# Closing phase of the last batch: order of wide products, bias additions and row-block stores

A Trainium2 kernel in Tile, reviewed for correctness before it was run.

## The reference

~~~python
import numpy as np
import jax
import jax.numpy as jnp
def _softmax(x, axis=-1):
    return jax.nn.softmax(x, axis=axis)
def _gelu(x):
    return jax.nn.gelu(x, approximate=True)
def _silu(x):
    return jax.nn.silu(x)
def _sigmoid(x):
    return jax.nn.sigmoid(x)
def _layernorm(x, axis=-1, eps=1e-05):
    m = jnp.mean(x, axis=axis, keepdims=True)
    v = jnp.var(x, axis=axis, keepdims=True)
    return (x - m) / jnp.sqrt(v + eps)
def _scatter_add(tgt, idx, src, axis=0):
    return tgt.at[idx].add(src)
def _segment_sum(src, seg, n):
    return jax.ops.segment_sum(src, seg, n)
kernel_name = 'mk_adaln_ffn_d1_seqx_r2_a36507'
def setup_inputs(seed: int=0):
    np.random.seed(seed)
    _w = jnp.asarray
    def _rec_inputs():
        import jax
        import jax.numpy as jnp
        _rk = jax.random.key(seed)
        x = -0.000125 + 0.9999 * jax.random.normal(jax.random.fold_in(_rk, 1), (4, 1024, 1024), jnp.float32)
        _lenS = 1024 - jax.random.randint(jax.random.fold_in(_rk, 7), (4,), 0, max(1, 1024 // 4) + 1, jnp.int32)
        _lenS2 = 1024 - jax.random.randint(jax.random.fold_in(_rk, 8), (4,), 0, max(1, 1024 // 4) + 1, jnp.int32)
        fside_BxSxS_0 = -1.52775e-05 + 0.999936 * jax.random.normal(jax.random.fold_in(_rk, 11), (4, 1024, 1024), jnp.float32)
        cond_512 = -5.03954e-05 + 1.00559 * jax.random.normal(jax.random.fold_in(_rk, 12), (4, 256), jnp.float32)
        return (x, fside_BxSxS_0, cond_512)
    x, fside_BxSxS_0, cond_512 = _rec_inputs()
    def _L0_cond_setup():
        import jax, jax.numpy as jnp
        from jax import lax
        import numpy as np
        B, T, C, TD = (8, 1024, 1024, 256)
        def _bi_wkv(r, k, v, w, u, time_emb):
            tf = jax.nn.sigmoid(jnp.sum(time_emb, axis=-1))[:, None, None]
            decay = jnp.exp(-jnp.exp(w.astype(jnp.float32)))[None, :] * (0.5 + 0.5 * tf[:, :, 0])
            kf = k.astype(jnp.float32)
            vf = v.astype(jnp.float32)
            ek = jnp.exp(jnp.minimum(kf, 30.0))
            ekv = ek * vf
            def step(carry, x):
                a, b = carry
                ekv_t, ek_t = x
                a = a * decay + ekv_t
                b = b * decay + ek_t
                return ((a, b), (a, b))
            ekv_t = jnp.swapaxes(ekv, 0, 1)
            ek_t = jnp.swapaxes(ek, 0, 1)
            init = (jnp.zeros_like(decay), jnp.zeros_like(decay))
            _, (nf, df) = lax.scan(step, init, (ekv_t, ek_t))
            _, (nb, db) = lax.scan(step, init, (ekv_t, ek_t), reverse=True)
            nf = jnp.swapaxes(nf, 0, 1)
            df = jnp.swapaxes(df, 0, 1)
            nb = jnp.swapaxes(nb, 0, 1)
            db = jnp.swapaxes(db, 0, 1)
            euk = jnp.exp(jnp.minimum(u.astype(jnp.float32)[None, None, :] + kf, 30.0))
            num = nf + nb - ekv + euk * vf
            den = df + db - ek + euk
            base = jax.nn.sigmoid(r.astype(jnp.float32)) * (num / jnp.maximum(den, 1e-08))
            out = base * (0.8 + 0.2 * tf)
            return out.astype(r.dtype)
        key = jax.random.key(seed)
        ks = jax.random.split(key, 6)
        return {'r': jax.random.normal(ks[0], (B, T, C), dtype=jnp.float32), 'k': jax.random.normal(ks[1], (B, T, C), dtype=jnp.float32), 'v': jax.random.normal(ks[2], (B, T, C), dtype=jnp.float32), 'w': jax.random.normal(ks[3], (C,), dtype=jnp.float32), 'u': jax.random.normal(ks[4], (C,), dtype=jnp.float32), 'time_emb': jax.random.normal(ks[5], (B, TD), dtype=jnp.float32)}
    _L0_cond_all = _L0_cond_setup()
    _L0_cond_in = {k: v for k, v in _L0_cond_all.items() if k in ('w', 'u')}
    del _L0_cond_all
    def _L0_ffn_setup():
        import jax, jax.numpy as jnp
        import numpy as np
        def binarize_weight(w):
            alpha = jnp.mean(jnp.abs(w), axis=tuple(range(1, w.ndim)), keepdims=True)
            bw = jnp.where(w >= 0, 1.0, -1.0) * alpha
            return jax.lax.stop_gradient(bw - w) + w
        key = jax.random.key(seed)
        k1, k2, k3 = jax.random.split(key, 3)
        in_features, out_features = (1024, 1024)
        x = jax.random.normal(k1, (8, 1024, in_features), dtype=jnp.float32)
        std = np.sqrt(2.0 / out_features).astype(np.float32)
        weight = jax.random.normal(k2, (out_features, in_features), dtype=jnp.float32) * std
        bias = jax.random.normal(k3, (out_features,), dtype=jnp.float32) * 0.01
        return {'x': x, 'weight': weight, 'bias': bias}
    _L0_ffn_all = _L0_ffn_setup()
    _L0_ffn_in = {k: v for k, v in _L0_ffn_all.items() if k in ('weight', 'bias')}
    del _L0_ffn_all
    return {'x': x, 'fside_BxSxS_0': fside_BxSxS_0, 'cond_512': cond_512, 'L0_cond_w': _L0_cond_in['w'], 'L0_cond_u': _L0_cond_in['u'], 'L0_ffn_weight': _L0_ffn_in['weight'], 'L0_ffn_bias': _L0_ffn_in['bias']}
def reference(x, fside_BxSxS_0, cond_512, L0_cond_w, L0_cond_u, L0_ffn_weight, L0_ffn_bias):
    import jax
    import jax.numpy as jnp
    def _L0_cond_ref(r, k, v, w, u, time_emb):
        import jax, jax.numpy as jnp
        from jax import lax
        import numpy as np
        B, T, C, TD = (8, 1024, 1024, 256)
        def _bi_wkv(r, k, v, w, u, time_emb):
            tf = jax.nn.sigmoid(jnp.sum(time_emb, axis=-1))[:, None, None]
            decay = jnp.exp(-jnp.exp(w.astype(jnp.float32)))[None, :] * (0.5 + 0.5 * tf[:, :, 0])
            kf = k.astype(jnp.float32)
            vf = v.astype(jnp.float32)
            ek = jnp.exp(jnp.minimum(kf, 30.0))
            ekv = ek * vf
            def step(carry, x):
                a, b = carry
                ekv_t, ek_t = x
                a = a * decay + ekv_t
                b = b * decay + ek_t
                return ((a, b), (a, b))
            ekv_t = jnp.swapaxes(ekv, 0, 1)
            ek_t = jnp.swapaxes(ek, 0, 1)
            init = (jnp.zeros_like(decay), jnp.zeros_like(decay))
            _, (nf, df) = lax.scan(step, init, (ekv_t, ek_t))
            _, (nb, db) = lax.scan(step, init, (ekv_t, ek_t), reverse=True)
            nf = jnp.swapaxes(nf, 0, 1)
            df = jnp.swapaxes(df, 0, 1)
            nb = jnp.swapaxes(nb, 0, 1)
            db = jnp.swapaxes(db, 0, 1)
            euk = jnp.exp(jnp.minimum(u.astype(jnp.float32)[None, None, :] + kf, 30.0))
            num = nf + nb - ekv + euk * vf
            den = df + db - ek + euk
            base = jax.nn.sigmoid(r.astype(jnp.float32)) * (num / jnp.maximum(den, 1e-08))
            out = base * (0.8 + 0.2 * tf)
            return out.astype(r.dtype)
        return _bi_wkv(r, k, v, w, u, time_emb)
    def _L0_ffn_ref(x, weight, bias):
        import jax, jax.numpy as jnp
        import numpy as np
        def binarize_weight(w):
            alpha = jnp.mean(jnp.abs(w), axis=tuple(range(1, w.ndim)), keepdims=True)
            bw = jnp.where(w >= 0, 1.0, -1.0) * alpha
            return jax.lax.stop_gradient(bw - w) + w
        bw = binarize_weight(weight)
        return jnp.einsum('bsi,oi->bso', x, bw) + bias
    x = x + _L0_ffn_ref(_L0_cond_ref(x, fside_BxSxS_0, fside_BxSxS_0, L0_cond_w, L0_cond_u, cond_512), L0_ffn_weight, L0_ffn_bias)
    return x
_drawn_inputs = setup_inputs
def setup_inputs(seed=0):
    import zlib
    import numpy as np
    out = dict(_drawn_inputs(seed))
    spreads = {}
    factors = {'L0_ffn_bias': 6.25}
    for name, (base, spread) in spreads.items():
        noise = np.random.default_rng([zlib.crc32(name.encode()), seed]).standard_normal(out[name].shape)
        drawn = base * np.exp(spread * noise) if base else spread * noise
        out[name] = jnp.asarray(drawn.astype(out[name].dtype))
    for name, factor in factors.items():
        out[name] = (out[name] * factor).astype(out[name].dtype)
    return out
~~~

## The kernel before

This version passed the check below.

~~~python
from contextlib import ExitStack
import math
import concourse.bass as bass
import concourse.tile as tile
from concourse import mybir
from concourse.masks import make_identity
from concourse._compat import with_exitstack
F32 = mybir.dt.float32
F32R = mybir.dt.float32r
AF = mybir.ActivationFunctionType
ALU = mybir.AluOpType
AX = mybir.AxisListType
E30 = math.exp(30.0)
G_MIN = 2.0**-40
F32_MAX = 3.4028234663852886e38
@with_exitstack
def kernel_body(
    ctx: ExitStack,
    tc: tile.TileContext,
    x: bass.AP,
    kv: bass.AP,
    time_emb: bass.AP,
    w: bass.AP,
    u: bass.AP,
    weight: bass.AP,
    bias: bass.AP,
    out: bass.AP,
):
    nc = tc.nc
    P = 128
    B, T, C = x.shape
    TD = time_emb.shape[1]
    NT = T // P
    NC = C // P
    H = 512
    NH = T // H
    PER = H // P
    const = ctx.enter_context(tc.tile_pool(name="const", bufs=1))
    gpool = ctx.enter_context(tc.tile_pool(name="gpool", bufs=3 * NC - 1))
    rows = ctx.enter_context(tc.tile_pool(name="rows", bufs=2))
    gate_rows = ctx.enter_context(tc.tile_pool(name="gate_rows", bufs=4))
    resid = ctx.enter_context(tc.tile_pool(name="resid", bufs=2))
    work = ctx.enter_context(tc.tile_pool(name="work", bufs=2))
    eu_pool = ctx.enter_context(tc.tile_pool(name="eu_pool", bufs=3))
    own = ctx.enter_context(tc.tile_pool(name="own", bufs=2))
    den_pool = ctx.enter_context(tc.tile_pool(name="den_pool", bufs=3))
    num_pool = ctx.enter_context(tc.tile_pool(name="num_pool", bufs=3))
    ps_c = ctx.enter_context(tc.tile_pool(name="ps_c", bufs=1, space=bass.MemoryType.PSUM))
    ps_k = ctx.enter_context(tc.tile_pool(name="ps_k", bufs=1, space=bass.MemoryType.PSUM))
    ps_g = ctx.enter_context(tc.tile_pool(name="ps_g", bufs=1, space=bass.MemoryType.PSUM))
    ps_o = ctx.enter_context(tc.tile_pool(name="ps_o", bufs=3, space=bass.MemoryType.PSUM))
    k_rows = {}
    sg_rows = {}
    x_res = {}
    x_pairs = {}
    k_ps = {}
    sg_ps = {}
    dens = {}
    nums = {}
    eus = {}
    euks = {}
    gated = {}
    inits = {}
    prods = {}
    z_sb = {}
    turned = {}
    w_rows = {}
    def log_exp_tables():
        nc.scalar.preload_act_table_set("natural_log_exp_and_others")
    def column_block(t, g):
        b, cc = divmod(g, NC)
        return t[b, :, cc * P : (cc + 1) * P].rearrange("(n p) c -> p n c", p=P)
    def load_k(g):
        t = rows.tile([P, NT, P], F32, tag="k_rows", name=f"k_rows_{g}")
        nc.sync.dma_start(out=t, in_=column_block(kv, g))
        k_rows[g] = t
    def load_gate(g):
        t = gate_rows.tile([P, NT, P], F32, tag="sg_rows", name=f"sg_rows_{g}")
        nc.sync.dma_start(out=t, in_=column_block(x, g))
        sg_rows[g] = t
    def act_gate(g):
        nc.scalar.activation(sg_rows[g], sg_rows[g], AF.Sigmoid)
    def group(q):
        b, r = divmod(q, NH * NC)
        h, oc = divmod(r, NC)
        return b, h, oc
    def pair_of(t, q):
        b, h, oc = group(q)
        return t[b, h * H : (h + 1) * H, oc * P : (oc + 2) * P].rearrange(
            "(n p) c -> p n c", p=P
        )
    def hold(q, t):
        x_pairs[q] = t
        x_res[q], x_res[q + 1] = t[:, :, :P], t[:, :, P:]
    def stage(q):
        t = resid.tile([P, PER, 2 * P], F32, tag="x_res", name=f"staged_{q}")
        hold(q, t)
    def store(q):
        nc.sync.dma_start(out=pair_of(out, q), in_=x_pairs[q])
    def add_x(b, n):
        rows = slice(2 * n * P, 2 * (n + 1) * P)
        nc.gpsimd.dma_start(
            out=out[b, rows, :], in_=x[b, rows, :], accum_op=ALU.add, max_dma_last_dim=8192
        )
    def column(tag, *shape):
        return const.tile([P, *shape], F32, tag=tag, name=tag)
    ident = column("ident", P)
    make_identity(nc, ident)
    setup = own.tile([P, T], F32, tag="euk", name="setup")
    ub_rows = setup[: 2 * NC, :P]
    w_channels = setup[:NC, H : H + P]
    ones = setup[:B, P : 2 * P]
    emb = setup[:B, 2 * P : 2 * P + TD]
    tf_col = const.tile([B, 1], F32, tag="tf_col", name="tf_col")
    tf_diag = const.tile([B, B], F32, tag="tf_diag", name="tf_diag")
    wub = column("wub", 3, NC)
    bias_col = wub[:, 2, :]
    half = column("half", B)
    neg_s = column("neg_s", B)
    ew = column("ew", NC)
    dec0 = column("dec0", NC)
    decay = column("decay", B, NC)
    gain = column("gain", B, NC)
    inv_g = column("inv_g", B, NC)
    ln_g = column("ln_g", B, NC)
    u_g = column("u_g", B, NC)
    top = column("top", B, NC)
    floor = column("floor", B, NC)
    bank = ps_c.tile([P, H], F32, tag="bank", name="bank")
    decay_ps = bank[:, : B * NC].rearrange("p (b n) -> p b n", n=NC)
    edge = column("edge", B, NC)
    def scalars_of_batches():
        nc.vector.memset(ones, 1.0)
        nc.vector.tensor_reduce(tf_col, emb, AX.X, ALU.add)
        nc.scalar.activation(tf_col, tf_col, AF.Exp, scale=-1.0)
        nc.vector.tensor_scalar(tf_col, tf_col, 1.0, F32_MAX, ALU.add, ALU.min)
        nc.vector.reciprocal(tf_col, tf_col)
        nc.vector.tensor_scalar(tf_diag, ident[:B, :B], tf_col, None, ALU.mult)
    def spread_tf():
        tf = ps_o.tile([P, B], F32, tag="po", name="tf")
        nc.tensor.matmul(tf, ones, tf_diag, start=True, stop=True)
        return tf
    def decay_of_channels(wub_ps):
        nc.tensor.transpose(wub_ps[:, :NC], w_channels, ident[:NC, :NC])
        nc.vector.tensor_copy(wub[:, 0, :], wub_ps[:, :NC])
        nc.scalar.activation(ew, wub[:, 0, :], AF.Exp)
        nc.scalar.activation(dec0, ew, AF.Exp, scale=-1.0)
    def others_of_channels(wub_ps):
        ub = wub_ps[:, NC : 3 * NC]
        nc.tensor.transpose(ub, ub_rows, ident[: 2 * NC, : 2 * NC])
        nc.scalar.copy(wub[:, 1:, :], ub.rearrange("p (i n) -> p i n", n=NC))
    def over_batches(t):
        return t.unsqueeze(1).to_broadcast([P, B, NC])
    def scalars_of_both(tf):
        nc.vector.tensor_scalar(half, tf, 0.5, 0.5, ALU.mult, ALU.add)
        nc.vector.tensor_mul(
            decay, over_batches(dec0), half.unsqueeze(2).to_broadcast([P, B, NC])
        )
        nc.vector.tensor_copy(decay_ps, decay)
        nc.gpsimd.tensor_scalar(gain, decay, -1.0, 1.0, ALU.mult, ALU.add)
        nc.gpsimd.tensor_scalar(edge, decay, 1.0, None, ALU.add)
        nc.gpsimd.tensor_mul(gain, gain, edge)
        nc.gpsimd.tensor_scalar(gain, gain, G_MIN, None, ALU.max)
    def scalars_of_own_terms():
        nc.scalar.activation(ln_g, gain, AF.Ln)
        nc.gpsimd.tensor_sub(u_g, over_batches(wub[:, 1, :]), ln_g)
        nc.vector.reciprocal(inv_g, gain)
        nc.gpsimd.tensor_scalar(top, inv_g, E30, None, ALU.mult)
        nc.gpsimd.tensor_mul(edge, decay, inv_g)
        nc.gpsimd.tensor_scalar(floor, inv_g, 1e-8, None, ALU.mult)
    def scalars_needed_late(tf):
        nc.vector.tensor_scalar(neg_s, tf, -0.2, -0.8, ALU.mult, ALU.add)
        nc.gpsimd.tensor_scalar(neg_s, neg_s, 1.0 / C, None, ALU.mult)
    wT = const.tile([P, NC, C], F32R, tag="wT", name="wT")
    alpha = const.tile([P, NC], F32, tag="alpha", name="alpha")
    out_scale = column("out_scale", B, NC)
    shift = const.tile([P, 1], F32, tag="shift", name="shift")
    def load_weight(oc):
        wr = resid.tile([P, C], F32, tag="x_res", name=f"w_rows_{oc}")
        nc.sync.dma_start(out=wr, in_=weight[oc * P : (oc + 1) * P, :])
        w_rows[oc] = wr
    def prepare_weight(oc):
        wr = w_rows[oc]
        for h in range(NC // PER):
            tr = ps_o.tile([P, PER, P], F32, tag="po", name=f"wtr_{oc}_{h}")
            for j in range(PER):
                ic = h * PER + j
                nc.tensor.transpose(tr[:, j, :], wr[:, ic * P : (ic + 1) * P], ident)
            nc.scalar.activation(
                wT[:, h * PER : (h + 1) * PER, oc * P : (oc + 1) * P],
                tr,
                AF.Sign,
                scale=2.0**100,
                bias=shift,
            )
        nc.scalar.activation(wr, wr, AF.Abs, accum_out=alpha[:, oc : oc + 1])
    def out_scales():
        for b in range(B):
            nc.scalar.activation(
                out_scale[:, b, :], alpha, AF.Copy, scale=neg_s[:, b : b + 1]
            )
    def pe_transpose_k(g):
        kT = ps_k.tile([P, T], F32, tag="kT", name=f"kT_{g}")
        for s in range(NT):
            nc.tensor.transpose(kT[:, s * P : (s + 1) * P], k_rows[g][:, s, :], ident)
        k_ps[g] = kT
    def pe_transpose_gate(g):
        t = ps_g.tile([P, T], F32, tag="sgT", name=f"sgT_{g}")
        for s in range(NT):
            nc.tensor.transpose(t[:, s * P : (s + 1) * P], sg_rows[g][:, s, :], ident)
        sg_ps[g] = t
    def act_exponentials(g):
        b, cc = divmod(g, NC)
        den = den_pool.tile([P, T], F32, tag="den", name=f"den_{g}")
        nc.scalar.activation(den, k_ps[g], AF.Exp)
        dens[g] = den
    def act_own_exponentials(g):
        b, cc = divmod(g, NC)
        eu = eu_pool.tile([P, T], F32, tag="eu", name=f"eu_{g}")
        nc.scalar.activation(eu, k_ps[g], AF.Exp, bias=u_g[:, b, cc : cc + 1])
        eus[g] = eu
    halves = [slice(h * H, (h + 1) * H) for h in range(NH)]
    first_parts = [slice(0, H // 2), slice(H // 2, H), slice(H, T)]
    first_rows = []
    first_ps = []
    def load_first_k():
        for i, ts in enumerate(first_parts):
            t = rows.tile([P, NT, P], F32, tag="k_rows", name="k_rows_0") if i == 0 else (
                eu_pool.tile([P, NT, P], F32, tag="eu", name=f"k_rows_0_{i}")
            )
            blocks = slice(ts.start // P, ts.stop // P)
            nc.sync.dma_start(out=t[:, blocks, :], in_=column_block(kv, 0)[:, blocks, :])
            first_rows.append(t)
            if i == 0:
                nc.sync.dma_start(out=emb, in_=time_emb)
    def pe_transpose_first_k(i):
        ts = first_parts[i]
        pool, tag = (ps_k, "kT") if i == 2 else (ps_o, "po")
        t = pool.tile([P, ts.stop - ts.start], F32, tag=tag, name=f"kT_0_{i}")
        for j in range(ts.start // P, ts.stop // P):
            at = j * P - ts.start
            nc.tensor.transpose(t[:, at : at + P], first_rows[i][:, j, :], ident)
        first_ps.append(t)
    def act_first_exponentials(i):
        if i == 0:
            dens[0] = den_pool.tile([P, T], F32, tag="den", name="den_0")
        nc.scalar.activation(dens[0][:, first_parts[i]], first_ps[i], AF.Exp)
    def first_numerator(i):
        ts = first_parts[i]
        if i == 0:
            nums[0] = num_pool.tile([P, T], F32, tag="num", name="num_0")
        num = nums[0]
        nc.vector.scalar_tensor_tensor(
            num[:, ts], dens[0][:, ts], E30, first_ps[i], ALU.min, ALU.mult
        )
        nc.vector.tensor_tensor_scan(
            num[:, ts],
            decay_ps[:, 0, :1].to_broadcast([P, ts.stop - ts.start]),
            num[:, ts],
            num[:, ts.start - 1 : ts.start] if i else 0.0,
            ALU.mult,
            ALU.add,
        )
    def first_own_terms():
        eu = eu_pool.tile([P, T], F32, tag="eu", name="eu_0")
        euk = own.tile([P, T], F32, tag="euk", name="euk_0")
        eus[0], euks[0] = eu, euk
        for i, ts in enumerate(first_parts):
            nc.scalar.activation(eu[:, ts], first_ps[i], AF.Exp, bias=u_g[:, 0, :1])
            nc.vector.scalar_tensor_tensor(
                euk[:, ts], eu[:, ts], top[:, 0, :1], first_ps[i], ALU.min, ALU.mult
            )
    def pool_clamp(g):
        nc.gpsimd.tensor_scalar(dens[g], dens[g], E30, 0.0, ALU.min, ALU.max)
    def dve_numerator_terms(g):
        num = num_pool.tile([P, T], F32, tag="num", name=f"num_{g}")
        nc.vector.scalar_tensor_tensor(num, dens[g], E30, k_ps[g], ALU.min, ALU.mult)
        nums[g] = num
    def dve_own_terms(g):
        b, cc = divmod(g, NC)
        euk = own.tile([P, T], F32, tag="euk", name=f"euk_{g}")
        nc.vector.scalar_tensor_tensor(
            euk, eus[g], top[:, b, cc : cc + 1], k_ps[g], ALU.min, ALU.mult
        )
        euks[g] = euk
    def decay_row(g):
        b, cc = divmod(g, NC)
        return decay_ps[:, b, cc : cc + 1].to_broadcast([P, T])
    def forward(g, t):
        nc.vector.tensor_tensor_scan(t, decay_row(g), t, 0.0, ALU.mult, ALU.add)
    def act_edge(g, t, which):
        b, cc = divmod(g, NC)
        init = work.tile([P, 1], F32, tag=which, name=f"{which}_{g}")
        nc.scalar.activation(
            init, t[:, T - 1 :], AF.Copy, scale=edge[:, b, cc : cc + 1]
        )
        inits[g, which] = init
    def backward(g, t, which):
        back = t[:, ::-1]
        nc.vector.tensor_tensor_scan(
            back, decay_row(g), back, inits[g, which], ALU.mult, ALU.add
        )
    def dma_own_numerator(g):
        nc.gpsimd.dma_start(out=nums[g], in_=euks[g], accum_op=ALU.add)
    def dve_denominator(g, ts=slice(0, T)):
        b, cc = divmod(g, NC)
        nc.vector.scalar_tensor_tensor(
            dens[g][:, ts], eus[g][:, ts], top[:, b, cc : cc + 1], dens[g][:, ts],
            ALU.min, ALU.add,
        )
    def floor_den(g, ts=slice(0, T), engine=nc.gpsimd):
        b, cc = divmod(g, NC)
        engine.tensor_scalar(
            dens[g][:, ts], dens[g][:, ts], F32_MAX, floor[:, b, cc : cc + 1],
            ALU.min, ALU.max,
        )
    def act_log(g, ts=slice(0, T)):
        b, cc = divmod(g, NC)
        nc.scalar.activation(
            eus[g][:, ts], dens[g][:, ts], AF.Ln, scale=gain[:, b, cc : cc + 1]
        )
    def act_reciprocal(g, ts=slice(0, T)):
        b, cc = divmod(g, NC)
        rec = eus[g][:, ts]
        nc.scalar.activation(
            rec, rec, AF.Exp, scale=-1.0, bias=ln_g[:, b, cc : cc + 1]
        )
    def den_product(g, ts=slice(0, T), engine=nc.gpsimd):
        engine.tensor_mul(dens[g][:, ts], dens[g][:, ts], eus[g][:, ts])
    def num_product(g, ts=slice(0, T), engine=nc.gpsimd):
        engine.tensor_mul(nums[g][:, ts], nums[g][:, ts], eus[g][:, ts])
    def dve_newton_gate(g, ts=slice(0, T)):
        den = dens[g][:, ts]
        nc.vector.scalar_tensor_tensor(
            den, den, -2.0, sg_ps[g][:, ts], ALU.add, ALU.mult
        )
    def gated_product(g, ts=slice(0, T), engine=nc.gpsimd):
        engine.tensor_mul(nums[g][:, ts], dens[g][:, ts], nums[g][:, ts])
    def act_hi(g, h):
        t = gpool.tile([P, 2, H], F32R, tag="gated", name=f"gated_{g}_{h}")
        nc.scalar.copy(t[:, 0, :], nums[g][:, h * H : (h + 1) * H])
        gated[divmod(g, NC) + (h,)] = t
    def lo_part(g, h, engine=nc.gpsimd):
        t = gated[divmod(g, NC) + (h,)]
        engine.tensor_sub(
            t[:, 1, :], nums[g][:, h * H : (h + 1) * H], t[:, 0, :].bitcast(F32)
        )
    def pe_product(q, blocks):
        b, h, oc = group(q)
        if q not in prods:
            prods[q] = ps_o.tile([P, H], F32, tag="po", name=f"po_{q}")
        for cc in blocks:
            for i in range(2):
                nc.tensor.matmul(
                    prods[q],
                    wT[:, cc, oc * P : (oc + 1) * P],
                    gated[b, cc, h][:, i, :],
                    start=(cc == 0 and i == 0),
                    stop=(cc == NC - 1 and i == 1),
                )
    def act_scale(q):
        b, h, oc = group(q)
        one = slice(oc, oc + 1)
        z = work.tile([P, H], F32, tag="z", name=f"z_{q}")
        nc.scalar.activation(
            z, prods[q], AF.Identity, scale=out_scale[:, b, one], bias=bias_col[:, one]
        )
        z_sb[q] = z
    def pe_turn(q):
        t = ps_o.tile([P, PER, P], F32, tag="po", name=f"turned_{q}")
        for s in range(PER):
            nc.tensor.transpose(t[:, s, :], z_sb[q][:, s * P : (s + 1) * P], ident)
        turned[q] = t
    wide = {}
    x_rows = {}
    last = B - 1
    def load_x_rows(n, pool, tag):
        t = pool.tile([P, C], F32, tag=tag, name=f"x_rows_{n}")
        nc.sync.dma_start(out=t, in_=x[last, n * P : (n + 1) * P, :])
        x_rows[n] = t
    alpha_of_rows = const.tile([NC, P], F32, tag="alpha_of_rows", name="alpha_of_rows")
    alpha_dram = nc.dram_tensor("alpha_of_last", (C,), F32, kind="Internal").ap()
    def store_alpha():
        t = ps_o.tile([NC, P], F32, tag="po", name="alpha_turned")
        nc.tensor.transpose(t, out_scale[:, last, :], ident)
        nc.scalar.copy(alpha_of_rows, t)
        nc.sync.dma_start(
            out=alpha_dram.rearrange("(n p) -> n p", p=P), in_=alpha_of_rows
        )
    def load_along_rows(pool, tag, name, values):
        t = pool.tile([P, C], F32, tag=tag, name=name)
        nc.sync.dma_start(out=t, in_=values.unsqueeze(0).to_broadcast([P, C]))
        return t
    def open_wide(n, part):
        if n == 2:
            wide[2, 0] = ps_o.tile([P, H], F32, tag="po", name="wide_t")
            wide[2, 1] = bank
        elif n in (0, 3, 5):
            pool, tag = (ps_g, "sgT") if n == 3 else (ps_k, "kT")
            t = pool.tile([P, 2, H], F32, tag=tag, name=f"wide_{n}")
            wide[n, 0], wide[n, 1] = t[:, 0, :], t[:, 1, :]
        else:
            t = ps_o.tile([P, H], F32, tag="po", name=f"wide_{n}_{part}")
            wide[n, part] = t
    def pe_wide_columns(t, n, cols, blocks, ends=(0, NC - 1)):
        h, s = divmod(n, PER)
        for cc in blocks:
            for i in range(2):
                nc.tensor.matmul(
                    t,
                    gated[last, cc, h][:, i, s * P : (s + 1) * P],
                    wT[:, cc, cols],
                    start=(cc == ends[0] and i == 0),
                    stop=(cc == ends[1] and i == 1),
                )
    def pe_wide_product(n, part, blocks):
        if (n, part) not in wide:
            open_wide(n, part)
        pe_wide_columns(wide[n, part], n, columns(part), blocks)
    def columns(part):
        return slice(part * H, (part + 1) * H)
    def leave_columns(ps, n, cols):
        nc.vector.tensor_mul(ps, ps, alpha_rows[:, cols])
        xs = x_rows[n][:, cols]
        nc.vector.tensor_add(xs, xs, ps)
    def leave_wide(n, part):
        leave_columns(wide[n, part], n, columns(part))
    begun = NT - 2
    partial_ps = {}
    partials = []
    def pe_partial(part):
        t = ps_o.tile([P, H], F32, tag="po", name=f"partial_{part}")
        pe_wide_columns(t, begun, columns(part), range(NC - 3), (0, NC - 4))
        partial_ps[part] = t
    def act_partial(part):
        if part == 0:
            partials.append(resid.tile([P, C], F32, tag="x_res", name="partial"))
        nc.scalar.copy(partials[0][:, columns(part)], partial_ps[part])
    def act_leave(q):
        if q % 2 == 0:
            stage(q)
        nc.scalar.copy(x_res[q], turned[q])
        if q % 2 == 1:
            store(q - 1)
    steps = B * NC
    lag = NC + 1
    front, back = range(NC // 2), range(NC // 2, NC)
    parts = {g: [[] for _ in range(5)] for g in range(steps)}
    late = {g: [] for g in range(steps)}
    groups = NH * NC
    def pieces(qs):
        return [(q, part) for q in qs for part in (front, back)]
    def fill(g, part, items):
        for i, piece in enumerate(items):
            ahead, at = divmod(part + i, 5)
            parts[g + ahead][at].append(piece)
    for g in range(lag, 2 * NC + 1):
        q = 2 * (g - lag)
        for part, piece in (
            (0, (q, range(0, 4))), (1, (q, range(4, 7))), (2, (q, range(7, 8))),
            (2, (q + 1, range(0, 2))), (3, (q + 1, range(2, 5))), (4, (q + 1, range(5, 8))),
        ):
            parts[g][part].append(piece)
    q, g = groups, 2 * NC
    fill(g, 4, pieces(range(q, 2 * q)))
    parts[g + 1][0] = [(q, range(NC // 2, NC - 1))]
    parts[g + 1][1].insert(0, (q, range(NC - 1, NC)))
    q, g = 2 * groups, 3 * NC
    for i in range(3):
        parts[g][1 + i].append((q + i, front))
        (parts[g][2 + i] if i < 2 else parts[g + 1][0]).append((q + i, range(NC // 2, NC - 1)))
        late[g + 1].append((q + i, range(NC - 1, NC)))
    for part, piece in enumerate(pieces((q + 3, q + 4))):
        parts[g + 1][1 + part].append(piece)
    fill(g + 2, 0, pieces(range(q + 5, q + groups)))
    adds = {g: [] for g in range(steps + 1)}
    for b in range(B - 1):
        for n in range(NT // 2):
            adds[min((b + 2) * NC + 2 * n, steps)].append((b, n))
    gates = {g: (g + 1, g + 2) if g % 2 == 1 and g < steps - 1 else () for g in range(steps)}
    gates[0] = (0, 1)
    gate_loads = {g: [g + 2 if g <= NC else g + 3] for g in range(steps - 3)}
    gate_loads[NC].append(NC + 3)
    gate_loads[steps - 3] = []
    g = 3 * NC
    gates[g], gates[g + 1] = gates[g + 1], ()
    gate_loads[g] = []
    with tc.manual_schedule():
        nc.scalar.dma_start(out=w_channels, in_=w.rearrange("(n c) -> n c", c=P))
        log_exp_tables()
        load_first_k()
        for i, v in enumerate((u, bias)):
            nc.gpsimd.dma_start(
                out=ub_rows[i * NC : (i + 1) * NC, :],
                in_=v.rearrange("(n c) -> n c", c=P),
            )
        load_k(1)
        load_gate(0)
        load_gate(1)
        nc.vector.memset(shift, 2.0**-60)
        wub_ps = ps_g.tile([P, T], F32, tag="sgT", name="wub_ps")
        scalars_of_batches()
        decay_of_channels(wub_ps)
        pe_transpose_first_k(0)
        tf = spread_tf()
        act_first_exponentials(0)
        scalars_of_both(tf)
        pe_transpose_first_k(1)
        act_first_exponentials(1)
        pe_transpose_first_k(2)
        act_first_exponentials(2)
        others_of_channels(wub_ps)
        first_numerator(0)
        first_numerator(1)
        scalars_of_own_terms()
        first_numerator(2)
        first_own_terms()
        scalars_needed_late(tf)
        fresh, ready, scaled, leaving = [], [], [], []
        def product(pieces):
            for q, blocks in pieces:
                pe_product(q, blocks)
                if blocks[-1] == NC - 1:
                    fresh.append(q)
        def done():
            while fresh:
                ready.append(fresh.pop(0))
        def scale():
            while ready:
                scaled.append(ready.pop(0))
                act_scale(scaled[-1])
        def turn():
            if scaled:
                leaving.append(scaled.pop(0))
                pe_turn(leaving[-1])
        def leave():
            if leaving:
                act_leave(leaving.pop(0))
        for g in range(steps):
            b, cc = divmod(g, NC)
            final = g == steps - 1
            if g + 2 < steps:
                load_k(g + 2)
                for i in gate_loads[g]:
                    load_gate(i)
            else:
                load_x_rows(g + 2 - steps, rows, "k_rows")
                load_x_rows(g + 4 - steps, gate_rows, "sg_rows")
            if g < NC:
                load_weight(g)
            if final:
                alpha_rows = load_along_rows(den_pool, "den", "alpha_rows", alpha_dram)
            if g > 0:
                dve_denominator(g - 1)
                dma_own_numerator(g - 1)
            for i in adds[g]:
                add_x(*i)
            if final:
                done()
            scale()
            if final:
                act_partial(1)
            done()
            if g > 1:
                act_hi(g - 2, 0)
                act_hi(g - 2, 1)
            product(parts[g][0])
            if final:
                pe_wide_product(1, 1, range(NC - 3))
                pe_wide_product(2, 0, range(NC - 3))
            turn()
            if g > 0:
                floor_den(g - 1)
            if g > 0 and not adds[g]:
                act_log(g - 1)
            pool_clamp(g)
            if g > 1:
                lo_part(g - 2, 0)
                lo_part(g - 2, 1)
            product(late[g][:2])
            if late[g]:
                done()
            if g > 0:
                forward(g, nums[g])
            act_edge(g, nums[g], "edge_num")
            if g > 0 and adds[g]:
                act_log(g - 1)
            if g > 0:
                act_reciprocal(g - 1)
                den_product(g - 1)
            if g > 0:
                dve_own_terms(g)
            scale()
            done()
            leave()
            if 1 <= g <= NC:
                prepare_weight(g - 1)
            if g == NC:
                out_scales()
            if not final:
                pe_transpose_k(g + 1)
                product(late[g][2:])
                act_exponentials(g + 1)
                act_own_exponentials(g + 1)
            scale()
            product(parts[g][1])
            turn()
            if final:
                for i in ((1, 0), (1, 1), (2, 0)):
                    pe_wide_product(*i, range(NC - 3, NC - 2))
                pe_wide_product(0, 0, range(NC - 2))
            backward(g, nums[g], "edge_num")
            if final:
                dma_own_numerator(g)
            if g > 0:
                num_product(g - 1)
            forward(g, dens[g])
            act_edge(g, dens[g], "edge_den")
            leave()
            done()
            scale()
            product(parts[g][2])
            if g == steps - 2:
                pe_partial(0)
            if g > 0:
                dve_newton_gate(g - 1)
            if g > 0 and not final:
                gated_product(g - 1)
            for i in gates[g]:
                act_gate(i)
            if gates[g]:
                log_exp_tables()
            pe_transpose_gate(g)
            if g == 3 * NC - 1:
                load_gate(g + 4)
            product(parts[g][3])
            turn()
            if g == steps - 2:
                leave()
                act_partial(0)
                pe_partial(1)
            if parts[g][4]:
                done()
            product(parts[g][4])
            if g == steps - 2:
                pe_wide_product(1, 0, range(NC - 3))
            leave()
            backward(g, dens[g], "edge_den")
            if not final:
                dve_numerator_terms(g + 1)
            if g == NC:
                store_alpha()
        g = steps - 1
        for n in (begun, 4):
            load_x_rows(n, gate_rows, "sg_rows")
        for ts in halves:
            dve_denominator(g, ts)
        for ts in halves:
            floor_den(g, ts, nc.vector)
            act_log(g, ts)
        for ts in halves:
            act_reciprocal(g, ts)
        gate = num_pool.tile([P, T], F32, tag="num", name="gate_of_last")
        nc.scalar.copy(gate, sg_ps[g])
        sg_ps[g] = gate
        for i in ((0, 1), (2, 1), (3, 0), (3, 1)):
            pe_wide_product(*i, range(NC - 2))
        gated_product(g - 1, engine=nc.vector)
        for h in range(NH):
            act_hi(g - 1, h)
        for h, ts in enumerate(halves):
            den_product(g, ts, nc.vector)
            num_product(g, ts, nc.vector)
            dve_newton_gate(g, ts)
            gated_product(g, ts, nc.vector)
            act_hi(g, h)
            lo_part(g - 1, h, nc.vector)
            lo_part(g, h, nc.vector)
        for n in (5, 7):
            load_x_rows(n, eu_pool, "eu")
        bias_rows = load_along_rows(eu_pool, "eu", "bias_rows", bias)
        def add_bias(n, engine=nc.vector):
            engine.tensor_add(x_rows[n], x_rows[n], bias_rows)
        def store_rows(n, cols=slice(0, C)):
            nc.sync.dma_start(
                out=out[last, n * P : (n + 1) * P, cols], in_=x_rows[n][:, cols]
            )
        add_bias(begun, nc.gpsimd)
        nc.gpsimd.tensor_mul(partials[0], partials[0], alpha_rows)
        nc.gpsimd.tensor_add(x_rows[begun], x_rows[begun], partials[0])
        for i in adds[steps]:
            add_x(*i)
        waiting = [(n, part) for n in range(4) for part in range(2)]
        for i in waiting:
            pe_wide_product(*i, range(NC - 2, NC))
        for i in waiting:
            leave_wide(*i)
        for n, part, biased in (
            (4, 0, (0, 1)), (4, 1, (4,)), (5, 0, ()), (5, 1, (5,)), (7, 0, (2, 3)), (7, 1, (7,))
        ):
            pe_wide_product(n, part, range(NC))
            for i in ((0, 1) if part else ()) if n == 5 else (part,):
                leave_wide(n, i)
            for i in biased:
                add_bias(i)
                store_rows(i)
        for cols in (slice(0, H), slice(H, 3 * H // 2), slice(3 * H // 2, C)):
            t = ps_o.tile([P, cols.stop - cols.start], F32, tag="po", name=f"rest_{cols.start}")
            pe_wide_columns(t, begun, cols, range(NC - 3, NC), (NC - 3, NC - 1))
            leave_columns(t, begun, cols)
            store_rows(begun, cols)
_INS = [
    'x', 'fside_BxSxS_0', 'cond_512', 'L0_cond_w', 'L0_cond_u', 'L0_ffn_weight', 'L0_ffn_bias'
]
_OUTS = [((4, 1024, 1024), 'float32')]
def kernel(**inputs):
    import numpy as _np
    import concourse.bacc as _bacc
    import concourse.tile as _tile
    from concourse import mybir as _mybir
    from concourse.bass_utils import run_bass_kernel_spmd as _run
    nc = _bacc.Bacc("TRN2", target_bir_lowering=False, num_devices=1)
    arrays, args = {}, []
    for name in _INS:
        a = _np.ascontiguousarray(inputs[name])
        arrays[f"in_{name}_dram"] = a
        args.append(nc.dram_tensor(f"in_{name}_dram", a.shape, _mybir.dt.from_np(a.dtype), kind="ExternalInput").ap())
    for i, (shape, dtype) in enumerate(_OUTS):
        dt = _mybir.dt.from_np(_np.dtype(dtype))
        args.append(nc.dram_tensor(f"out_{i}_dram", shape, dt, kind="ExternalOutput").ap())
    with _tile.TileContext(nc) as tc:
        kernel_body(tc, *args)
    r = _run(nc, [arrays], core_ids=[0])
    got = tuple(r.results[0][f"out_{i}_dram"] for i in range(len(_OUTS)))
    return got[0]
~~~

## The change

The last batch is finished in row layout. Each 128-row block of x is loaded, the scaled product (in two column halves, except for block 6) and the bias along the rows are added, and the block is stored. The change regroups the bias additions and stores in the closing loop, so that block 7 is handled together with block 5 and the last trip issues only product work. This should take a full-row bias addition and a 512 KiB store off the tail, ahead of the remainder of block 6.

~~~diff
--- before.py
+++ after.py
@@ -695,9 +695,9 @@
             pe_wide_product(*i, range(NC - 2, NC))
         for i in waiting:
             leave_wide(*i)
         for n, part, biased in (
-            (4, 0, (0, 1)), (4, 1, (4,)), (5, 0, ()), (5, 1, (5,)), (7, 0, (2, 3)), (7, 1, (7,))
+            (4, 0, (0, 1)), (4, 1, (4,)), (5, 0, ()), (5, 1, (5, 7)), (7, 0, (2, 3)), (7, 1, ())
         ):
             pe_wide_product(n, part, range(NC))
             for i in ((0, 1) if part else ()) if n == 5 else (part,):
                 leave_wide(n, i)
~~~

## The check

The check is the build for the chip, then a run in the instruction-level simulator with its race detector on. The run must end, and the outputs must be finite and agree with the reference within bounds. The ways it can end:

A. it passes
B. a data race: two accesses to the same memory (SBUF, PSUM or DRAM) that nothing orders, a PSUM bank conflict among them
C. a semaphore race: a wait that different increments can meet, or an increment or clear that is not ordered with a wait and can change what the wait sees
D. deadlock or hang: instructions wait on each other for ever, whether the build finds the cycle, the simulator stops, or the run times out
E. NaN or inf turns up in an output or on the way
F. wrong values: finite, but they differ from the reference by more than the check allows
G. a read of memory that was never written or still holds another tile's data, or an access out of bounds
H. the build refuses the kernel: no space, an operand or instruction that the hardware rules do not allow, or a check of the builder such as low-precision accumulation
I. the chip stops the program with an error

## The review, before the run

The edit changes one table. Block 7 moves from the `biased` tuple of trip `(7, 1)` to that of trip `(5, 1)`. Matmuls, PSUM allocations and loads keep their order.

**Trace of the closing loop (VectorE and the SP queue)**
- `(4,0)`: product; `leave_wide(4,0)`; bias and store of blocks 0 and 1. Both were left completely by `for i in waiting: leave_wide(*i)`. Safe.
- `(4,1)`: `leave_wide(4,1)`; bias and store of block 4. Both halves are done. Safe.
- `(5,0)`: product only.
- `(5,1)`: `leave_wide(5,0)` and `leave_wide(5,1)`; bias and store of 5, which is safe. Then `add_bias(7)` and `store_rows(7)`.
- `(7,0)`: product of the first half; `leave_wide(7,0)`; bias and store of 2 and 3. Safe.
- `(7,1)`: product of the second half; `leave_wide(7,1)`; nothing is stored.

**Least trusted place: `store_rows(7)` in trip `(5, 1)`.** At that point `x_rows[7]` holds only the x loaded by `for n in (5, 7): load_x_rows(n, eu_pool, "eu")` plus `bias_rows`. The product reaches it only through `nc.vector.tensor_add(xs, xs, ps)` in `leave_columns`, which runs in the two later trips. Adding the bias early is harmless, because the additions commute. Storing early is not.

No second store repairs it. `store_rows(begun, cols)` covers block 6. `add_x` covers `range(B - 1)`. The `act_leave`/`store` path covers groups of batches 0 to 2. So `out[3, 896:1024, :]` is written once, as x + bias, and the later sums stay in SBUF.

**Size of the error.** The weight has std sqrt(2/1024) ≈ 0.044, so alpha ≈ 0.035. The gated input is roughly 0.4 to 0.5 rms, and 1024 random signs multiply that by 32. The missing term is about 0.5 rms on 131,072 elements, with peaks near 2, beside an x of rms 1. Over the whole output the relative L2 error is about 7 %. The kernel splits its gated operand into hi and lo parts to keep precision, and a loss of this size is far beyond rounding.

**Race on `x_rows[7]`.** The store reads the tile and `leave_wide(7,0)` writes it afterwards. Both go through tracked tile accesses, so the vector write waits for the store's completion. The DMA therefore reads a stable x + bias. This is an ordered stale store, not a race.

**DRAM.** Each row block of the last batch still goes to its own range, written once. Block 6 goes out in three disjoint column slices.

**Slots and deadlock.** `po` keeps three slots, and the sequence wide_4, wide_7, rest tiles is unchanged. Block 5 uses `kT`. The `eu` tag still holds blocks 5 and 7 and `bias_rows`. The new wait (VectorE on the store of block 7) depends on a DMA that needs `add_bias(7)`, which VectorE has already issued, and nothing that comes later in the code. There is no cycle.

**PSUM.** For the `pe_wide_product` calls the accumulation flags come from `pe_wide_columns` with `ends` of 0 and NC - 1, as before. Blocks 4, 5 and 7 start and stop within one call.

**Uninitialised reads.** `x_rows[7]` and `bias_rows` are fully loaded before `add_bias(7)`, and the tracked dependencies order those loads. Everything stored is written and finite.

**Build.** No shape, dtype or operand changes. A final vector write that nobody reads is legal.

Chances: A 2 %, B 1 %, C 0.5 %, D 0.5 %, E 0.3 %, F 95 %, G 0.3 %, H 0.3 %, I 0.1 %.

Forecast: F

## The result

The version gave wrong values.

~~~text
output 0 (4, 1024, 1024): relative error 8.418e-02 (under 2e-2 is asked for); farthest at (3, 958, 630): 0.8074341416358948 for -1.9307820796966553
~~~

## The repair

A later version passed the same check. Against the failing version:

~~~diff
--- before.py
+++ after.py
@@ -703,7 +703,9 @@
                 leave_wide(n, i)
             for i in biased:
                 add_bias(i)
-                store_rows(i)
+                if i != 7:
+                    store_rows(i)
+        store_rows(7)
         for cols in (slice(0, H), slice(H, 3 * H // 2), slice(3 * H // 2, C)):
             t = ps_o.tile([P, cols.stop - cols.start], F32, tag="po", name=f"rest_{cols.start}")
             pe_wide_columns(t, begun, cols, range(NC - 3, NC), (NC - 3, NC - 1))
~~~

## Why

**The fault.** The change moved block 7 from the tuple of trip `(7, 1)` to `(5, 1, (5, 7))`. For each entry of `biased` the loop does two things: `add_bias(i)` and `store_rows(i)`. Only the first may come early.

The order for block 7 in the failing version, from the loop's code:

1. `load_x_rows(n, eu_pool, "eu")` fills `x_rows[7]` with x.
2. Trip `(5, 1)`: `add_bias(7)` makes it x + bias.
3. Trip `(5, 1)`: `store_rows(7)` sends x + bias to `out[3, 896:1024, :]`.
4. Trip `(7, 0)`: `leave_wide(7, 0)` adds the product for columns 0 to 511, in SBUF.
5. Trip `(7, 1)`: `leave_wide(7, 1)` adds the product for columns 512 to 1023, in SBUF.

The product reaches the rows only through `nc.vector.tensor_add(xs, xs, ps)`, and nothing stores the tile after step 3. The store of block 6 names `begun`, and `add_x` runs for `range(B - 1)`. The whole scaled product of block 7 is therefore lost from the output.

**The message.** The farthest point, (3, 958, 630), is in batch `last` = 3. Row 958 is row 62 of block 7, since 7 · 128 = 896. Column 630 is in the second half. Reading the pair as result for reference, the result lacks −1.931 − 0.807 = −2.738, which is the size of a missing product term.

If the relative error is an L2 ratio, block 7 is 1/32 of the output and sqrt(1/32) = 0.177. Then 0.0842 / 0.177 = 0.476, so the missing term has about 0.48 of the output's rms. That gives an rms near 0.54 beside an x of rms 1, in line with the review's estimate.

**The repair.** `if i != 7:` stops the store in trip `(5, 1)`. The added `store_rows(7)` stands after the loop, so it follows both `leave_wide(7, 0)` and `leave_wide(7, 1)` in code order. The store now reads x + bias + product.

This is a cure and silences nothing. The early `add_bias(7)` stays, and it was never the fault: the additions commute up to rounding, and the repaired version passed with it.

The two lines do different work. The guard alone would leave those rows of `out` without any store (not run). The late store alone would write the rows twice, first with stale data and then complete (not run).

**Not settled.** The message does not define its metric, and it names one point, in the second half of the columns. That the first half is also missing follows from the code order, not from the message. No map of the errors by row block was shown.

## On a chip

A chip would be expected to give the same wrong rows, without any error: the store is placed before the two product additions, and ordering it correctly against them only keeps the stale data intact. This rests on the code; no chip run is shown.

## The review in hindsight

The review was right, and the step that decided it was to follow one block through every trip instead of reading the changed tuple as a list of bias additions. It separated the two actions in the loop body: "Adding the bias early is harmless, because the additions commute. Storing early is not." It then looked for a second store and ruled out each candidate, which made the loss certain.

It also closed the race by noting that the later vector write waits for the store, so that the stale data is ordered. That separates F from B. Its estimate of about 7 % was close to the reported 8.418e-02. Its "peaks near 2" was low, as the difference at the farthest point is about 2.74, but this did not bear on the forecast.

## What to carry to other kernels

When an entry moves between rows of a schedule table, list everything the loop body does for that entry and check each action alone against the last write to its data. Here the bias addition could move ahead of the product and the store could not. For every output range, find the last store and the last write whose value it has to carry, and confirm that the store comes later in code order. Dependency tracking orders a store against a later write, but it does not tell that the store was meant to come after that write.
